# A change to a kernel

A Trainium2 kernel in raw Bass. Each change is traced through the code before it is run; then its result is given, and at the end why.

## The inputs

From the reference program:

~~~python
kernel_name = 'mk_conv_seq_d4_conv_nchw512_r2_ae8121'
~~~

The reference program's inputs, by name, type and shape:

~~~text
x: float32 [8, 256, 32, 32]
L0_conv_gn_scale: float32 [256]
L0_conv_gn_bias: float32 [256]
L0_conv_qkv_w: float32 [768, 256]
L0_conv_qkv_b: float32 [768]
L0_conv_proj_w: float32 [256, 256]
L0_conv_proj_b: float32 [256]
L1_conv_Wa: float32 [192, 256]
L1_conv_Wo: float32 [256, 128]
L1_conv_gamma: float32 [1]
L2_conv_gn_weight: float32 [256]
L2_conv_gn_bias: float32 [256]
L2_conv_qkv_weight: float32 [768, 256]
L2_conv_qkv_bias: float32 [768]
L2_conv_proj_weight: float32 [256, 256]
L2_conv_proj_bias: float32 [256]
L3_conv_gamma: float32 [256]
L3_conv_beta: float32 [256]
L3_conv_w_qkv: float32 [768, 256]
L3_conv_w_out: float32 [256, 256]
L3_conv_b_out: float32 [256]
~~~

## The kernel

This version passes the check below. Parts that the changes do not touch are left out, as marked.

~~~python
from contextlib import ExitStack
import concourse.bass as bass
from concourse import mybir
F32 = mybir.dt.float32
F32R = mybir.dt.float32r
BF16 = mybir.dt.bfloat16
ALU = mybir.AluOpType
ACT = mybir.ActivationFunctionType
AX_X = mybir.AxisListType.X
P = 128
B = 8
C = 256
N = 1024
T = C // P
HEADS = 8
DH = C // HEADS
HPT = P // DH
QW = 512
NQ = N // QW
KC = N // P
QT = QW // P
HC1 = 32
VC1 = C // 2
EPS = 1e-5
SCALE = float(DH) ** -0.5
SPLIT = 3 * DH
MAXROW = SPLIT
ROWS = MAXROW + 2 * HPT
SCORE_BANKS = 2
MAX_BANKS = 3
PROB_SLOTS = 4
POOLED = 7
LAST_PIECE = 28
ROW_SLOTS = 4
LAG = 2
STEPS = {1: KC // HPT, 2: KC, 3: KC}
MAXIMA = {1: QT * NQ, 2: HPT * QT * NQ, 3: HPT * QT * NQ}
COLS = {name: T * i for i, name in enumerate(
# ... lines 39 to 41 left out
CONST_COLS = 3 * P + T
def normalise(layer):
    return ([("stats", layer, t, i) for t in range(T) for i in range(NQ)]
            + [("norm", layer), ("side", layer, "mean"), ("affine", layer)])
def split_operand(layer, m):
    return [x for i in range(NQ) for x in (("side", layer, "qk", m, i), ("stack", layer, m, i))]
def side(layer, what, n):
    return [("side", layer, what, i) for i in range(n)]
def channel_attention(first):
    if first:
        return ([("load",)] + normalise(0) + [("side", 0, "rows")] + side(0, "turn", KC // 2))
    return ([("side", 0, "gram"), ("side", 0, "keys"), [("side", 0, "logits"), ("softmax0",)]]
            + [("side", 0, x) for x in ("attv", "attb", "projb", "mix")] + side(0, "out", T * NQ))
def before_layer1():
    return split_operand(1, 0) + side(1, "v", 2)
def after_layer1(rest=True):
    more = split_operand(2, 0) + split_operand(2, 1) + side(2, "v", KC // 2)
    return side(1, "out", T * NQ) + [("save",)] + normalise(2) + (more if rest else [])
def spread(first, last, pieces):
    return [(first + (last - first) * (2 * i + 1) // (2 * len(pieces)), x) for i, x in enumerate(pieces)]
def turn(opening, groups, closing=None):
    return opening, groups, closing
def group_sequence():
    end, after = LAST_PIECE, 13
    late2_qk = split_operand(2, 2) + split_operand(2, 3)
    out3 = side(3, "out", T * NQ) + [("store",)]
    late2 = [(2, 0, spread(0, after, late2_qk[:4]) + spread(after, end, late2_qk[4:] + out3))]
    late2_first = [(2, 0, spread(0, end, late2_qk))]
    def layer2(prior, following):
        a = (normalise(3) if prior else []) + [("reload",)] + (channel_attention(True) if following else [])
        q3 = split_operand(3, 0) + split_operand(3, 1) if prior else []
        v3 = side(3, "v", KC // 2) if prior else []
        c = channel_attention(False) if following else []
        return [(2, 1, spread(0, end, a)), (2, 2, spread(0, end, c[:3] + q3 + v3)), (2, 3, spread(0, end, c[3:]))]
    out2 = side(2, "out", T * NQ)
    layer1 = [(1, 0, []), (1, 1, [])]
    q3 = split_operand(3, 2) + split_operand(3, 3)
    early3 = [x for x in q3[:4] if x[0] == "side"]
    def gap(pieces):
        return (None, None, pieces)
    first = ([gap(channel_attention(True) + channel_attention(False) + before_layer1())] + layer1
             + [gap(after_layer1())] + late2_first)
    second = layer2(False, True) + [gap(out2 + before_layer1())] + layer1 + [gap(after_layer1())] + late2_first
    steady = (layer2(True, True)
              + [(3, 0, spread(0, 12, before_layer1()) + spread(after, end, out2), 14), (1, 0, []),
                 (1, 1, [(4, early3[0]), (6, early3[1])]),
                 (3, 1, spread(0, 12, [x for x in q3 if x not in early3]) + spread(after, end, after_layer1(False)), 15),
                 (3, 2, spread(0, end, split_operand(2, 0) + split_operand(2, 1) + side(2, "v", KC // 2))),
                 (3, 3, [])] + late2)
    rest3 = [(3, 1, []), (3, 2, []), (3, 3, []), gap(out3)]
    last2 = layer2(True, False) + [(3, 0, spread(0, after, q3[:4]) + spread(after, end, out2 + q3[4:]))] + rest3
    last3 = ([gap(normalise(3) + split_operand(3, 0) + split_operand(3, 1) + side(3, "v", KC // 2)),
              (3, 0, spread(0, end, q3))] + rest3)
    return [first, second, steady, last2, last3]
RUNS = [1, 1, B - 2, 1, 1]
STEADY = 2
def flat(pieces):
    return [x for piece in pieces for x in (piece if isinstance(piece, list) else [piece])]
def plans():
    out = []
    late = []
    divides = []
    def advance(plan, x):
        if x[0] == "values" and x[3] == 0:
            plan += divides
            divides.clear()
        plan.append(x)
        if x[0] == "finish":
            divides.extend(("divide",) + x[1:] + (i,) for i in range(QT))
    turns = group_sequence()
    for n, groups in enumerate(turns):
        plan = []
        for at, (layer, g, pieces, *first_max) in enumerate(groups):
            if layer is None:
                for x in late:
                    advance(plan, x)
                late = []
                plan += divides + flat(pieces)
                divides.clear()
                following = groups[at + 1] if at + 1 < len(groups) else (None, 0, [])
                if following[0] is not None:
                    plan += [("max", following[0], following[1], a) for a in range(MAXIMA[following[0]])]
                    plan += [("maxrow", following[0], following[1]), ("rowcopy", following[0], following[1])]
                continue
            if at + 1 < len(groups):
                following = groups[at + 1]
            else:
                following = turns[n + 1][0] if n + 1 < len(turns) else (None, 0, [])
            nxt = [("max", following[0], following[1], a) for a in range(MAXIMA[following[0]])] if following[0] else []
            slots = STEPS[layer] * 4
            first_max = first_max[0] if first_max else 0
            last_max = slots - ROW_SLOTS
            n_max = len(nxt)
            placed = 0
            pieces = sorted(pieces, key=lambda x: x[0])
            for s in range(STEPS[layer]):
                for j in range(4):
                    plan.append(("score", layer, g, s, j))
                    slot = 4 * s + j
                    due = n_max * max(0, min(slot, last_max) - first_max + 1) // (last_max - first_max + 1)
                    plan += nxt[placed:due]
                    placed = due
                    if divides:
                        plan.append(divides.pop(0))
                    if following[0] and slot == slots - ROW_SLOTS + 1:
                        plan.append(("maxrow", following[0], following[1]))
                    if following[0] and slot == slots - ROW_SLOTS + 2:
                        plan.append(("rowcopy", following[0], following[1]))
                    while pieces and pieces[0][0] <= 4 * s + j:
                        plan += flat([pieces.pop(0)[1]])
                late.append(("values", layer, g, s))
                if s == STEPS[layer] - 1:
                    plan += flat([x for _, x in pieces])
                    late.append(("finish", layer, g))
                while len([x for x in late if x[0] == "values"]) > LAG:
                    advance(plan, late.pop(0))
                    if late[0][0] == "finish":
                        advance(plan, late.pop(0))
        out.append(plan)
    assert not late
    return out
class Events:
    def __init__(self, all_plans, events_of, weight=lambda e: 1):
        self.rank, self.events, self.weight = [], [], weight
        for plan in all_plans:
            events = [x for e in plan for x in events_of(e)]
            self.events.append(events)
            rank, n = {}, 0
            for e in events:
                n += weight(e)
                rank[e] = n
            self.rank.append(rank)
        self.total = [sum(weight(e) for e in events) for events in self.events]
        self.start = [sum(self.total[j] * RUNS[j] for j in range(i)) for i in range(len(all_plans))]
        self.ahead = 0 if self.start[STEADY] else 1
    def number(self, turn, e):
        return self.start[turn.n] + self.events[turn.n].index(e)
    def events_before(self, turn, here):
        return sum(turn.place[e] < turn.place[here] for e in self.events[turn.n])
    def slot(self, turn, e):
        assert self.total[STEADY] % PROB_SLOTS == 0
        return self.number(turn, e) % PROB_SLOTS
class Turn:
    def __init__(self, eng, all_plans, n, used=()):
        self.eng, self.n, self.plan = eng, n, all_plans[n]
        self.place = {}
        for i, e in enumerate(self.plan):
            self.place[e] = i
        self.base, self.used = {}, set()
        if n == STEADY:
            name = eng.engine.name
            self.values = [eng.alloc_register(f"awaited{i}_{name}") for i in range(2)]
            for i, events in enumerate(used):
                self.base[events] = eng.alloc_register(f"before{i}_{name}")
                eng.reg_mov(self.base[events], events.start[n] + events.ahead)
    def value(self, events, more):
        if self.n != STEADY:
            return events.start[self.n] + events.ahead + more
        self.used.add(events)
        assert events in self.base, events.events[self.n][:3]
        if more == 0:
            return self.base[events]
        self.values.reverse()
        self.eng.reg_add(self.values[0], self.base[events], more)
        return self.values[0]
    def before(self, events):
        return self.value(events, 0)
    def after(self, events, e, less=0):
        return self.value(events, events.rank[self.n][e] - less)
    def until(self, events, here):
        n = sum(events.weight(e) for e in events.events[self.n] if self.place[e] < self.place[here])
        return self.value(events, n)
    def last(self, events, any_of, here, at=None):
        ranks = [events.rank[self.n][e] for e in any_of
                 if e in events.rank[self.n] and self.place[at or e] < self.place[here]]
        if ranks:
            return self.value(events, max(ranks))
        prior = [self.n - 1] + ([self.n] if self.n == STEADY else [])
        back = [events.total[i] - events.rank[i][e] for i in prior for e in any_of
                if i >= 0 and e in events.rank[i]]
        return self.value(events, -min(back)) if back else None
    def steps_back(self, starts, start, n):
        i = starts.events[self.n].index(start) - n
        if i >= 0:
            return starts.events[self.n][i]
        prior = [self.n - 1] + ([self.n] if self.n == STEADY else [])
        found = {starts.events[k][i] for k in prior if k >= 0}
        assert len(found) <= 1
        return found.pop() if found else None
    def end(self):
        assert self.used == set(self.base), [x.events[self.n][:2] for x in set(self.base) - self.used]
        for events, register in self.base.items():
            self.eng.reg_add(register, register, events.total[self.n])
def build(nc, x, wqk0T, wv0, wp0T, rows0, waT1, woT1, wqkv2T, wp2T, wqkv3T, wp3T, cols, consts, scratch, out):
    PLANS = plans()
    def when(test, weight=lambda e: 1):
        return Events(PLANS, lambda e: [e] if test(e) else [], weight)
    LOADS_X = when(lambda e: e[0] == "load", lambda e: 16)
    SAVES = when(lambda e: e[0] == "save", lambda e: 16)
    RELOADS = when(lambda e: e[0] == "reload", lambda e: 16)
    STORES = when(lambda e: e[0] == "store", lambda e: 16)
    SIDE = when(lambda e: e[0] in ("side", "maxrow"))
    MAXES = when(lambda e: e[0] == "max")
    SCORES = when(lambda e: e[0] == "score")
    VALUES = when(lambda e: e[0] == "values")
    GROUPS = when(lambda e: e[0] == "finish")
    MAXROWS = when(lambda e: e[0] == "maxrow")
    NORMS = when(lambda e: e[0] == "norm")
    SOFTMAX0 = when(lambda e: e[0] == "softmax0")
    PIECES = when(lambda e: e[0] == "side" and e[2] == "qk")
    STEP_STARTS = when(lambda e: e[0] == "score" and e[4] == 0)
    def adds(e):
        if e[0] != "values":
            return []
        _, layer, g, s = e
        tiles = range(HPT * s, HPT * (s + 1)) if layer == 1 else [s]
        return [("add", layer, g, a) for a in tiles if a and (layer == 1 or a < POOLED)]
    ADDS = Events(PLANS, adds)
    STACKED = [Events(PLANS, lambda e, s=s: [e] if e[0] == "stack" and e[-1] % 2 == s else [],
                      lambda e: 16 * (6 if e[1] == 1 else 3)) for s in range(2)]
    OWN = {"stats": 1, "norm": 2, "softmax0": 4, "maxrow": 2, "divide": 1}
    def own_steps(e):
        if e[0] == "affine":
            return 6 if e[1] == 0 else 3
        if e[0] == "side":
            return 1 if e[2] == "mean" else 0
        return OWN.get(e[0], 0)
    VSTEPS = when(own_steps, own_steps)
    ctx = ExitStack()
    with ctx:
        def sb(name, shape, dt=F32):
            return ctx.enter_context(nc.sbuf_tensor(name, shape, dt))
        def sem(name):
            return ctx.enter_context(nc.semaphore(name))
# ... lines 276 to 295 left out
        att = sb("att", [P, T, N])
        att1 = att[:, 1, :]
# ... lines 298 to 312 left out
        vT1 = products0[:, :, :, :].rearrange("p a t c -> p (a t c)").rearrange("p (k c) -> p k c", c=VC1)
        vT = {1: vT1, 2: vT2, 3: vT3}
# ... lines 315 to 323 left out
        Q = sb("Q", [P, HEADS, N], F32R)
        K = sb("K", [P, HEADS, N], F32R)
        Q1, K1 = Q[:, HPT, :], K[:, HPT, :]
        maxpart = sb("maxpart", [P, QT * HPT, NQ])
        negmax = sb("negmax", [P, QT * HPT])
        maxsplit = sb("maxsplit", [P, QT * HPT, 2], BF16)
        prob = [sb(f"prob{i}", [P, HPT, QW]) for i in range(PROB_SLOTS)]
        acc = sb("acc", [P, HPT, QW])
        rsum = sb("rsum", [P, QW])
        psum = ctx.enter_context(nc.psum_tensor("psum", [P, 8, QW], F32))
        score_bank = [psum[:, i, :] for i in range(SCORE_BANKS)]
        max_bank = [psum[:, SCORE_BANKS + i, :] for i in range(MAX_BANKS)]
        values_bank = psum[:, 5, :]
# ... lines 337 to 364 left out
        exp_done = sem("exp_done")
        prob_used = sem("prob_used")
        added = sem("added")
        values_done = sem("values_done")
        group_done = sem("group_done")
        turned = sem("turned")
        block = ctx.enter_context(nc.Block())
        SEMAPHORES = [
# ... lines 373 to 375 left out
            (stacked[0], STACKED[0]), (stacked[1], STACKED[1]), (l0_ready, SOFTMAX0), (l0_exp, SOFTMAX0),
            (l0T_ready, SOFTMAX0), (max_full, MAXES), (max_free, MAXES), (maxsplit_ready, MAXROWS),
            (score_full, SCORES), (exp_done, SCORES), (prob_used, VALUES), (added, ADDS), (values_done, GROUPS),
            (group_done, GROUPS)]
        def col(name, t=None):
            a = COLS[name]
            return cols_sb[:, a:a + T] if t is None else cols_sb[:, a + t:a + t + 1]
        def image(ap, b):
            return ap[b].rearrange("(t p) n -> p t n", p=P)
        LOADS = [(wqk0_sb, wqk0T), (wv0_sb, wv0), (wp_sb[0], wp0T), (wa1_sb, waT1), (wqkv_sb[2], wqkv2T),
                 (wp_sb[2], wp2T), (wqkv_sb[3], wqkv3T), (wp_sb[3], wp3T)]
        N_LOADS = len(LOADS) + 4
        def head_rows(j):
            return slice(DH * j, DH * (j + 1))
        def run(eng, program, used):
            for n in range(len(PLANS)):
                b = Turn(eng, PLANS, n, used)
                if n == STEADY:
                    with eng.Fori(n - 1, n - 1 + RUNS[n]) as number:
                        program(b, number)
                        b.end()
                else:
                    program(b, sum(RUNS[:n]) - 1)
        @block.sync
        def _(sp):
            for semaphore, events in SEMAPHORES:
                if events.ahead:
                    sp.sem_inc(semaphore, events.ahead)
            for dst, src in LOADS:
                sp.dma_start(dst[:, :, :], src.rearrange("(t p) o -> p t o", p=P)).then_inc(loaded, 16)
            sp.dma_start(wo1_sb[:, :], woT1).then_inc(loaded, 16)
            sp.dma_start(rows0_sb[:, :], rows0).then_inc(loaded, 16)
            sp.dma_start(cols_sb[:, :], cols).then_inc(loaded, 16)
            sp.dma_start(const_sb[:, :], consts).then_inc(loaded, 16)
            def program(b, number):
                for e in b.plan:
                    if e[0] == "load":
                        done = b.last(NORMS, [("norm", 2)], e)
                        if done is not None:
                            sp.wait_ge(h_ready, done)
                        sp.dma_start(xa[:, :, :], image(x, number + 1)).then_inc(x_loaded, 16)
                    elif e[0] == "save":
                        sp.wait_ge(side_free, b.after(SIDE, ("side", 1, "out", T * NQ - 1)))
                        sp.dma_start(image(scratch, number + 1), xa[:, :, :]).then_inc(saved, 16)
                    elif e[0] == "reload":
                        done = b.last(NORMS, [("norm", 3)], e)
                        if done is not None:
                            sp.wait_ge(h_ready, done)
                        sp.wait_ge(saved, b.last(SAVES, [("save",)], e))
                        sp.dma_start(xb[:, :, :], image(scratch, number)).then_inc(reloaded, 16)
                    elif e[0] == "stack":
                        _, layer, m, i = e
                        t, s, part = m // 2, m % 2, slice(i * QW, (i + 1) * QW)
                        low = b.after(PIECES, ("side", layer, "qk", m, i))
                        users = [(2, T * NQ - 1)] if layer == 1 else [(user, NQ * t + NQ - 1) for user in (2, 3)]
                        if layer != 1 and t == T - 1:
                            users.append((1, NQ - 1))
                        used = b.last(SCORES, [("score", user, g, STEPS[user] - 1, 3) for user, g in users], e)
                        if used is not None:
                            sp.wait_ge(score_full, used)
                        sp.wait_ge(lo_ready, low)
                        if layer == 1:
                            q, k = slice(0, HC1), slice(HC1, 2 * HC1)
                            for dst, r, src in ((Q1, 0, hi[i][q]), (Q1, 1, hi[i][q]), (Q1, 2, lo[i][q]),
                                                (K1, 0, hi[i][k]), (K1, 1, lo[i][k]), (K1, 2, hi[i][k])):
                                sp.dma_start(dst[DH * r:DH * (r + 1), part].bitcast(F32),
                                             src.bitcast(F32)).then_inc(stacked[i], 16)
                        else:
                            dst = (Q, K)[s]
                            for r, src in enumerate((hi[i], hi[i], lo[i]) if s == 0 else (hi[i], lo[i], hi[i])):
                                sp.dma_start(dst[DH * r:DH * (r + 1), HPT * t:HPT * (t + 1), part].bitcast(F32),
                                             src[:, :].bitcast(F32)).then_inc(stacked[i], 16)
                    elif e[0] == "store":
                        sp.wait_ge(side_free, b.after(SIDE, ("side", 3, "out", T * NQ - 1)))
                        sp.dma_start(image(out, number - 1), hb[:, :, :]).then_inc(stored, 16)
            run(sp, program, [NORMS, SIDE, SCORES, PIECES, SAVES])
            sp.wait_ge(stored, STORES.ahead + 16 * B)
        @block.gpsimd
        def _(pool):
            pool.memset(K[MAXROW:ROWS, :, :].bitcast(F32), 0.0).then_inc(kones, 1)
            for j in range(HPT):
                for t in range(T):
                    pool.wait_ge(kones, 1 + 2 * (T * j + t))
                    pool.memset(K[MAXROW:MAXROW + 2 * j + 2, HPT * t + j, :].bitcast(F32), 1.0).then_inc(kones, 1)
                    pool.wait_ge(kones, 2 + 2 * (T * j + t))
                    pool.memset(K[MAXROW:MAXROW + max(2 * j, 1), HPT * t + j, :].bitcast(F32),
                                0.0 if j else 1.0).then_inc(kones, 1)
            pool.wait_ge(set_up, 4)
            def program(b, number):
                for e in b.plan:
                    if e[0] == "affine":
                        pool.wait_ge(var_ready, b.after(NORMS, ("norm", e[1])))
                        pool.tensor_tensor(rstd[:, :], gvar[:, :], half_power[:, :], ALU.pow).then_inc(rstd_ready, 1)
                    elif e[0] == "values":
                        _, layer, g, s = e
                        slot, before = prob[VALUES.slot(b, e)], prob[VALUES.slot(b, e) - 1]
                        for add in adds(e):
                            a = add[3]
                            j = a % HPT if layer == 1 else HPT - 1
                            pool.wait_ge(exp_done, b.last(SCORES, [("score", layer, g, s, j)], e))
                            if layer == 1:
                                total, this, first = acc[:, 0, :], slot[:, j, :], slot[:, 0, :]
                            else:
                                total, this, first = acc[:, :, :], slot[:, :, :], before[:, :, :]
                            if a == 1:
                                pool.wait_ge(values_done, b.until(GROUPS, e))
                            else:
                                pool.wait_ge(added, b.after(ADDS, add, 1))
                            pool.tensor_tensor(total, first if a == 1 else total, this, ALU.add).then_inc(added, 1)
            run(pool, program, [NORMS, SCORES, GROUPS, ADDS])
        @block.scalar
        def _(act):
            act.wait_ge(loaded, 16 * N_LOADS)
            act.activation(ident_bf[:, :], const_sb[:, IDENT:IDENT + P], ACT.Identity).then_inc(set_up, 1)
            def program(b, number):
                for e in b.plan:
# ... lines 492 to 534 left out
                    elif e[0] == "softmax0":
                        act.wait_ge(l0_ready, b.after(SOFTMAX0, e))
                        act.activation(l0[:, :, :], l0[:, :, :], ACT.Exp, scale=SCALE).then_inc(l0_exp, 1)
                    elif e[0] in ("maxrow", "rowcopy"):
                        _, layer, g = e
                        if e[0] == "maxrow":
                            act.wait_ge(side_full, b.after(SIDE, e))
                        if layer == 1:
                            if e[0] == "rowcopy":
# ... lines 544 to 549 left out
                                           side_bank[MAXROW:ROWS, :].unsqueeze(1).broadcast_to([2 * HPT, half, QW]))
                            if e[0] == "rowcopy":
                                ins.then_inc(side_free, 1)
                    elif e[0] == "score":
                        _, layer, g, s, j = e
                        start = ("score", layer, g, s, 0)
                        if j == 0:
                            lead = STEP_STARTS.start[b.n] - VALUES.start[b.n]
                            used = lead + STEP_STARTS.events[b.n].index(start) + 1 - PROB_SLOTS
                            if VALUES.start[b.n] + used > 0:
                                act.wait_ge(prob_used, b.value(VALUES, used))
                            old = b.steps_back(STEP_STARTS, start, PROB_SLOTS)
                            if old is not None:
                                _, old_layer, old_g, old_s, _ = old
                                a = HPT * old_s + HPT - 1 if old_layer == 1 else max(1, old_s)
                                if old_layer == 1 or old_s < POOLED:
                                    at = ("values", old_layer, old_g, old_s if old_layer == 1 else a)
                                    act.wait_ge(added, b.last(ADDS, [("add", old_layer, old_g, a)], e, at))
                        act.wait_ge(score_full, b.after(SCORES, e))
                        act.activation(prob[STEP_STARTS.slot(b, start)][:, j, :],
                                       score_bank[(SCORES.rank[b.n][e] - 1) % SCORE_BANKS], ACT.Exp,
                                       scale=1.0 if layer == 1 else SCALE).then_inc(exp_done, 1)
            run(act, program, [NORMS, STORES, SIDE, STACKED[0], STACKED[1], SOFTMAX0, SCORES, VALUES, ADDS])
        @block.vector
        def _(dve):
            dve.wait_ge(loaded, 16 * N_LOADS)
# ... lines 576 to 580 left out
            def program(b, number):
                for e in b.plan:
                    steps = [0]
                    def own(ins):
                        steps[0] += 1
                        ins.then_inc(vstep, 1)
                        dve.wait_ge(vstep, b.after(VSTEPS, e, own_steps(e) - steps[0]))
# ... lines 588 to 631 left out
                    elif e[0] == "side":
# ... lines 633 to 660 left out
                        elif what == "out":
# ... lines 662 to 679 left out
                            if i == T * NQ - 1:
                                dve.wait_ge(side_free, b.after(SIDE, e))
                    elif e[0] == "max":
                        _, layer, g, a = e
                        dve.wait_ge(max_full, b.after(MAXES, e))
                        bank = max_bank[(MAXES.rank[b.n][e] - 1) % MAX_BANKS]
                        dve.tensor_reduce(maxpart[:, a // NQ, a % NQ:a % NQ + 1], bank, AX_X,
                                          ALU.max).then_inc(max_free, 1)
                    elif e[0] == "maxrow":
                        _, layer, g = e
                        n = MAXIMA[layer] // NQ
                        dve.wait_ge(max_free, b.after(MAXES, ("max", layer, g, MAXIMA[layer] - 1)))
                        own(dve.tensor_reduce(negmax[:, 0:n], maxpart[:, 0:n, :], AX_X, ALU.max, negate=True))
                        rows = b.last(SIDE, [x for plan in PLANS for x in plan if x[0] == "maxrow"], e)
                        if rows is not None:
                            dve.wait_ge(side_free, rows)
                        own(dve.tensor_copy(maxsplit[:, 0:n, 0], negmax[:, 0:n]))
                        dve.tensor_tensor(maxsplit[:, 0:n, 1], negmax[:, 0:n], maxsplit[:, 0:n, 0],
                                          ALU.subtract).then_inc(maxsplit_ready, 1)
                    elif e[0] == "divide":
                        _, layer, g, i = e
                        if i == 0:
                            dve.wait_ge(values_done, b.last(GROUPS, [("finish", layer, g)], e))
                        part = slice(i * P, (i + 1) * P)
                        own(dve.reciprocal(rsum[:, part], sums_bank[:, part]))
                        dst = att1 if layer == 1 else att[:, g // NQ, :]
                        ins = dve.tensor_tensor(dst[:, (g % NQ) * QW + i * P:(g % NQ) * QW + (i + 1) * P],
                                                values_bank[:, part], rsum[:, part], ALU.mult)
                        if i == QT - 1:
                            ins.then_inc(group_done, 1)
                    assert steps[0] == own_steps(e), (e, steps)
            run(dve, program, [LOADS_X, VSTEPS, NORMS, SIDE, SOFTMAX0, PIECES, RELOADS, MAXES, GROUPS])
        @block.tensor
        def _(pe):
# ... lines 714 to 723 left out
            def program(b, number):
                for e in b.plan:
# ... lines 726 to 865 left out
                    elif e[0] == "score":
                        _, layer, g, s, j = e
                        r = SCORES.rank[b.n][e]
                        if r > SCORE_BANKS:
                            pe.wait_ge(exp_done, b.after(SCORES, e, SCORE_BANKS))
                        elif SCORES.start[b.n]:
                            pe.wait_ge(exp_done, b.before(SCORES))
                        if s == 0 and j == 0:
                            pe.wait_ge(side_free, b.last(SIDE, [("maxrow", layer, g)], e))
                        if layer == 1:
                            kt = HPT * s + j
# ... lines 877 to 880 left out
                            right = Q[0:ROWS, HPT * t + j, qc * QW:(qc + 1) * QW]
                        pe.matmul(score_bank[(r - 1) % SCORE_BANKS], left, right,
                                  start=True, stop=True).then_inc(score_full, 1)
                    elif e[0] == "values":
                        _, layer, g, s = e
                        slot = prob[VALUES.slot(b, e)]
                        if s == 0 and GROUPS.start[b.n] + GROUPS.events_before(b, e):
                            pe.wait_ge(group_done, b.until(GROUPS, e))
                        pe.wait_ge(exp_done, b.last(SCORES, [("score", layer, g, s, 3)], e))
                        if layer == 1:
                            for j in range(HPT):
                                kt = HPT * s + j
                                ins = pe.matmul(values_bank, vT1[:, kt, :], slot[:, j, :],
                                                start=(kt == 0), stop=(kt == KC - 1))
                        else:
                            for j in range(HPT):
                                head = HPT * (g // NQ) + j
                                ins = pe.matmul(values_bank[head_rows(j), :], vT[layer][:, s, head * DH:(head + 1) * DH],
                                                slot[:, j, :], start=(s == 0), stop=(s == KC - 1),
                                                tile_position=(0, DH * j))
                            if s >= POOLED:
                                for j in range(HPT):
                                    ins = pe.matmul(sums_bank[head_rows(j), :], ones[:, 0:DH], slot[:, j, :],
                                                    start=(s == POOLED), stop=False, tile_position=(0, DH * j))
                        ins.then_inc(prob_used, 1)
                    elif e[0] == "finish":
                        _, layer, g = e
                        add = ("add", layer, g, (KC if layer == 1 else POOLED) - 1)
                        at = ("values", layer, g, STEPS[1] - 1 if layer == 1 else POOLED - 1)
                        pe.wait_ge(added, b.last(ADDS, [add], e, at))
                        if layer == 1:
                            ins = pe.matmul(sums_bank, ones[:, :], acc[:, 0, :], start=True, stop=True)
                        else:
                            for j in range(HPT):
                                ins = pe.matmul(sums_bank[head_rows(j), :], ones[:, 0:DH], acc[:, j, :],
                                                start=(POOLED == KC), stop=True, tile_position=(0, DH * j))
                        ins.then_inc(values_done, 1)
            run(pe, program, [SIDE, NORMS, SOFTMAX0, GROUPS, MAXES, STACKED[0], STACKED[1], MAXROWS, SCORES, ADDS])
def kernel(**inputs):
# ... lines 920 to 923 left out
    def column(v):
        return v.reshape(T, P).T
    def beside(v):
        return v.reshape(T, HPT, DH, -1).transpose(0, 2, 1, 3).reshape(v.shape)
    def qkv(w):
        return np.concatenate([beside(w[:C]), beside(w[C:2 * C]), w[2 * C:]]).T
# ... lines 930 to 936 left out
        for at, width in ((MEAN8, C // 32), (MEAN32, C // 8)):
# ... lines 938 to 949 left out
    args = {k: nc.dram_tensor(f"in_{k}", v.shape, F32, kind="ExternalInput").ap() for k, v in arrays.items()}
    scratch = nc.dram_tensor("scratch", (B, C, N), F32, kind="Internal").ap()
    out = nc.dram_tensor("out_0", (B, C, N), F32, kind="ExternalOutput").ap()
# ... lines 953 to 956 left out
~~~

## The check

Each version is built for the chip and then run in the instruction-level simulator with its race detector on. The run must end, and the outputs must be finite and agree with the reference within bounds. A version can fail by a data race, a semaphore race, a deadlock, NaN or inf, wrong values, a read of memory that it has not written, or a refusal by the build. The simulator fills memory that was never written with NaN and refuses most reads of bytes that still belong to an earlier tile.

## Change 1, to the kernel above

~~~diff
--- before.py
+++ after.py
@@ -30,9 +30,10 @@
 MAX_BANKS = 3
 PROB_SLOTS = 4
 POOLED = 7
+AFTER_FINISH = 17
 LAST_PIECE = 28
-ROW_SLOTS = 4
-LAG = 2
+ROW_SLOTS = 3
+LAG = 2 * HPT
 STEPS = {1: KC // HPT, 2: KC, 3: KC}
 MAXIMA = {1: QT * NQ, 2: HPT * QT * NQ, 3: HPT * QT * NQ}
 COLS = {name: T * i for i, name in enumerate(
@@ -49,7 +50,7 @@
     return [("side", layer, what, i) for i in range(n)]
 def channel_attention(first):
     if first:
-        return ([("load",)] + normalise(0) + [("side", 0, "rows")] + side(0, "turn", KC // 2))
+        return (normalise(0) + [("side", 0, "rows")] + side(0, "turn", KC // 2))
     return ([("side", 0, "gram"), ("side", 0, "keys"), [("side", 0, "logits"), ("softmax0",)]]
             + [("side", 0, x) for x in ("attv", "attb", "projb", "mix")] + side(0, "out", T * NQ))
 def before_layer1():
@@ -59,16 +60,16 @@
     return side(1, "out", T * NQ) + [("save",)] + normalise(2) + (more if rest else [])
 def spread(first, last, pieces):
     return [(first + (last - first) * (2 * i + 1) // (2 * len(pieces)), x) for i, x in enumerate(pieces)]
-def turn(opening, groups, closing=None):
-    return opening, groups, closing
 def group_sequence():
-    end, after = LAST_PIECE, 13
+    after = AFTER_FINISH
+    end = LAST_PIECE
     late2_qk = split_operand(2, 2) + split_operand(2, 3)
     out3 = side(3, "out", T * NQ) + [("store",)]
     late2 = [(2, 0, spread(0, after, late2_qk[:4]) + spread(after, end, late2_qk[4:] + out3))]
     late2_first = [(2, 0, spread(0, end, late2_qk))]
     def layer2(prior, following):
-        a = (normalise(3) if prior else []) + [("reload",)] + (channel_attention(True) if following else [])
+        a = (([("load",)] if following else []) + (normalise(3) if prior else []) + [("reload",)]
+             + (channel_attention(True) if following else []))
         q3 = split_operand(3, 0) + split_operand(3, 1) if prior else []
         v3 = side(3, "v", KC // 2) if prior else []
         c = channel_attention(False) if following else []
@@ -77,16 +78,21 @@
     layer1 = [(1, 0, []), (1, 1, [])]
     q3 = split_operand(3, 2) + split_operand(3, 3)
     early3 = [x for x in q3[:4] if x[0] == "side"]
+    out1 = after_layer1(False)
     def gap(pieces):
         return (None, None, pieces)
-    first = ([gap(channel_attention(True) + channel_attention(False) + before_layer1())] + layer1
+    first = ([gap([("load",)] + channel_attention(True) + channel_attention(False) + before_layer1())] + layer1
              + [gap(after_layer1())] + late2_first)
     second = layer2(False, True) + [gap(out2 + before_layer1())] + layer1 + [gap(after_layer1())] + late2_first
     steady = (layer2(True, True)
-              + [(3, 0, spread(0, 12, before_layer1()) + spread(after, end, out2), 14), (1, 0, []),
-                 (1, 1, [(4, early3[0]), (6, early3[1])]),
-                 (3, 1, spread(0, 12, [x for x in q3 if x not in early3]) + spread(after, end, after_layer1(False)), 15),
-                 (3, 2, spread(0, end, split_operand(2, 0) + split_operand(2, 1) + side(2, "v", KC // 2))),
+              + [(3, 0, spread(0, 12, before_layer1()) + spread(after, end, out2),
+                  [(3, 1, 12, 0, 12), (1, 0, 8, 14, 21), (1, 0, None, 22, 22), (1, 1, 8, 23, 29)]),
+                 (1, 0, [], [(1, 1, None, 2, 2), (3, 1, 10, 0, 7)]),
+                 (1, 1, [(3, early3[0]), (6, early3[1])], [(3, 1, 10, 0, 4), (3, 1, None, 6, 6)]),
+                 (3, 1, spread(0, 12, [x for x in q3 if x not in early3]) + spread(after, end, out1[:-1]),
+                  [(3, 2, 32, 15, 28), (3, 2, None, 30, 30)]),
+                 (3, 2, [(0, out1[-1])]
+                  + spread(3, end, split_operand(2, 0) + split_operand(2, 1) + side(2, "v", KC // 2))),
                  (3, 3, [])] + late2)
     rest3 = [(3, 1, []), (3, 2, []), (3, 3, []), gap(out3)]
     last2 = layer2(True, False) + [(3, 0, spread(0, after, q3[:4]) + spread(after, end, out2 + q3[4:]))] + rest3
@@ -101,64 +107,57 @@
     out = []
     late = []
     divides = []
-    def advance(plan, x):
-        if x[0] == "values" and x[3] == 0:
-            plan += divides
-            divides.clear()
+    def advance(plan):
+        x = late.pop(0)
         plan.append(x)
-        if x[0] == "finish":
-            divides.extend(("divide",) + x[1:] + (i,) for i in range(QT))
+        if x[0] == "values" and x[3] == STEPS[x[1]] - 1:
+            plan += [("finish",) + x[1:3], ("evacuate",) + x[1:3]]
+            divides.extend(("divide",) + x[1:3] + (i,) for i in range(QT))
     turns = group_sequence()
     for n, groups in enumerate(turns):
         plan = []
-        for at, (layer, g, pieces, *first_max) in enumerate(groups):
+        sought = {}
+        def seek(layer, g, count):
+            first = sought.get((layer, g), 0)
+            sought[layer, g] = first + count
+            return [("max", layer, g, a) for a in range(first, first + count)]
+        for at, (layer, g, pieces, *maxima) in enumerate(groups):
+            following = groups[at + 1] if at + 1 < len(groups) else turns[n + 1][0] if n + 1 < len(turns) else (None,)
             if layer is None:
-                for x in late:
-                    advance(plan, x)
-                late = []
+                while late:
+                    advance(plan)
                 plan += divides + flat(pieces)
                 divides.clear()
-                following = groups[at + 1] if at + 1 < len(groups) else (None, 0, [])
-                if following[0] is not None:
-                    plan += [("max", following[0], following[1], a) for a in range(MAXIMA[following[0]])]
-                    plan += [("maxrow", following[0], following[1]), ("rowcopy", following[0], following[1])]
+                if following[0] is not None and at + 1 < len(groups):
+                    plan += seek(*following[:2], MAXIMA[following[0]])
+                    plan += [("maxrow",) + following[:2], ("rowcopy",) + following[:2]]
                 continue
-            if at + 1 < len(groups):
-                following = groups[at + 1]
-            else:
-                following = turns[n + 1][0] if n + 1 < len(turns) else (None, 0, [])
-            nxt = [("max", following[0], following[1], a) for a in range(MAXIMA[following[0]])] if following[0] else []
-            slots = STEPS[layer] * 4
-            first_max = first_max[0] if first_max else 0
-            last_max = slots - ROW_SLOTS
-            n_max = len(nxt)
-            placed = 0
+            slots = STEPS[layer] * HPT
+            if maxima:
+                maxima = maxima[0]
+            elif following[0] is not None:
+                maxima = [following[:2] + (MAXIMA[following[0]], 0, slots - ROW_SLOTS - 1),
+                          following[:2] + (None, slots - 2, slots - 2)]
             pieces = sorted(pieces, key=lambda x: x[0])
-            for s in range(STEPS[layer]):
-                for j in range(4):
-                    plan.append(("score", layer, g, s, j))
-                    slot = 4 * s + j
-                    due = n_max * max(0, min(slot, last_max) - first_max + 1) // (last_max - first_max + 1)
-                    plan += nxt[placed:due]
-                    placed = due
-                    if divides:
-                        plan.append(divides.pop(0))
-                    if following[0] and slot == slots - ROW_SLOTS + 1:
-                        plan.append(("maxrow", following[0], following[1]))
-                    if following[0] and slot == slots - ROW_SLOTS + 2:
-                        plan.append(("rowcopy", following[0], following[1]))
-                    while pieces and pieces[0][0] <= 4 * s + j:
-                        plan += flat([pieces.pop(0)[1]])
-                late.append(("values", layer, g, s))
-                if s == STEPS[layer] - 1:
-                    plan += flat([x for _, x in pieces])
-                    late.append(("finish", layer, g))
-                while len([x for x in late if x[0] == "values"]) > LAG:
-                    advance(plan, late.pop(0))
-                    if late[0][0] == "finish":
-                        advance(plan, late.pop(0))
+            for slot in range(slots):
+                s, j = slot // HPT, slot % HPT
+                plan.append(("score", layer, g, s, j))
+                late.append(("values", layer, g, s) if j == HPT - 1 else ("value", layer, g, s, j))
+                for to_layer, to_g, count, low, high in maxima:
+                    if count is None:
+                        if slot in (low, low + 1):
+                            plan.append((("maxrow", "rowcopy")[slot - low], to_layer, to_g))
+                    elif low <= slot <= high:
+                        due = [count * (x - low) // (high - low + 1) for x in (slot, slot + 1)]
+                        plan += seek(to_layer, to_g, due[1] - due[0])
+                if divides and slot % 2 == 0:
+                    plan.append(divides.pop(0))
+                while pieces and (pieces[0][0] <= slot or slot == slots - 1):
+                    plan += flat([pieces.pop(0)[1]])
+                while len(late) > LAG:
+                    advance(plan)
         out.append(plan)
-    assert not late
+    assert not late and not divides
     return out
 class Events:
     def __init__(self, all_plans, events_of, weight=lambda e: 1):
@@ -324,7 +323,8 @@
         Q = sb("Q", [P, HEADS, N], F32R)
         K = sb("K", [P, HEADS, N], F32R)
         Q1, K1 = Q[:, HPT, :], K[:, HPT, :]
-        maxpart = sb("maxpart", [P, QT * HPT, NQ])
+        maxpart = {layer: sb(f"maxpart{layer}", [P, QT * HPT, NQ]) for layer in (1, 2)}
+        maxpart[3] = maxpart[2]
         negmax = sb("negmax", [P, QT * HPT])
         maxsplit = sb("maxsplit", [P, QT * HPT, 2], BF16)
         prob = [sb(f"prob{i}", [P, HPT, QW]) for i in range(PROB_SLOTS)]
@@ -366,6 +366,7 @@
         prob_used = sem("prob_used")
         added = sem("added")
         values_done = sem("values_done")
+        evacuated = sem("evacuated")
         group_done = sem("group_done")
         turned = sem("turned")
         block = ctx.enter_context(nc.Block())
@@ -376,7 +377,7 @@
             (stacked[0], STACKED[0]), (stacked[1], STACKED[1]), (l0_ready, SOFTMAX0), (l0_exp, SOFTMAX0),
             (l0T_ready, SOFTMAX0), (max_full, MAXES), (max_free, MAXES), (maxsplit_ready, MAXROWS),
             (score_full, SCORES), (exp_done, SCORES), (prob_used, VALUES), (added, ADDS), (values_done, GROUPS),
-            (group_done, GROUPS)]
+            (evacuated, GROUPS), (group_done, GROUPS)]
         def col(name, t=None):
             a = COLS[name]
             return cols_sb[:, a:a + T] if t is None else cols_sb[:, a + t:a + t + 1]
@@ -550,6 +551,11 @@
                                            side_bank[MAXROW:ROWS, :].unsqueeze(1).broadcast_to([2 * HPT, half, QW]))
                             if e[0] == "rowcopy":
                                 ins.then_inc(side_free, 1)
+                    elif e[0] == "evacuate":
+                        _, layer, g = e
+                        act.wait_ge(values_done, b.after(GROUPS, ("finish", layer, g)))
+                        dst = att1 if layer == 1 else att[:, g // NQ, :]
+                        act.copy(dst[:, (g % NQ) * QW:(g % NQ + 1) * QW], values_bank).then_inc(evacuated, 1)
                     elif e[0] == "score":
                         _, layer, g, s, j = e
                         start = ("score", layer, g, s, 0)
@@ -569,7 +575,7 @@
                         act.activation(prob[STEP_STARTS.slot(b, start)][:, j, :],
                                        score_bank[(SCORES.rank[b.n][e] - 1) % SCORE_BANKS], ACT.Exp,
                                        scale=1.0 if layer == 1 else SCALE).then_inc(exp_done, 1)
-            run(act, program, [NORMS, STORES, SIDE, STACKED[0], STACKED[1], SOFTMAX0, SCORES, VALUES, ADDS])
+            run(act, program, [GROUPS, NORMS, STORES, SIDE, STACKED[0], STACKED[1], SOFTMAX0, SCORES, VALUES, ADDS])
         @block.vector
         def _(dve):
             dve.wait_ge(loaded, 16 * N_LOADS)
@@ -683,13 +689,13 @@
                         _, layer, g, a = e
                         dve.wait_ge(max_full, b.after(MAXES, e))
                         bank = max_bank[(MAXES.rank[b.n][e] - 1) % MAX_BANKS]
-                        dve.tensor_reduce(maxpart[:, a // NQ, a % NQ:a % NQ + 1], bank, AX_X,
+                        dve.tensor_reduce(maxpart[layer][:, a // NQ, a % NQ:a % NQ + 1], bank, AX_X,
                                           ALU.max).then_inc(max_free, 1)
                     elif e[0] == "maxrow":
                         _, layer, g = e
                         n = MAXIMA[layer] // NQ
                         dve.wait_ge(max_free, b.after(MAXES, ("max", layer, g, MAXIMA[layer] - 1)))
-                        own(dve.tensor_reduce(negmax[:, 0:n], maxpart[:, 0:n, :], AX_X, ALU.max, negate=True))
+                        own(dve.tensor_reduce(negmax[:, 0:n], maxpart[layer][:, 0:n, :], AX_X, ALU.max, negate=True))
                         rows = b.last(SIDE, [x for plan in PLANS for x in plan if x[0] == "maxrow"], e)
                         if rows is not None:
                             dve.wait_ge(side_free, rows)
@@ -698,13 +704,12 @@
                                           ALU.subtract).then_inc(maxsplit_ready, 1)
                     elif e[0] == "divide":
                         _, layer, g, i = e
+                        part = slice(i * P, (i + 1) * P)
+                        dst = (att1 if layer == 1 else att[:, g // NQ, :])[:, (g % NQ) * QW:(g % NQ + 1) * QW]
                         if i == 0:
-                            dve.wait_ge(values_done, b.last(GROUPS, [("finish", layer, g)], e))
-                        part = slice(i * P, (i + 1) * P)
+                            dve.wait_ge(evacuated, b.last(GROUPS, [("finish", layer, g)], e))
                         own(dve.reciprocal(rsum[:, part], sums_bank[:, part]))
-                        dst = att1 if layer == 1 else att[:, g // NQ, :]
-                        ins = dve.tensor_tensor(dst[:, (g % NQ) * QW + i * P:(g % NQ) * QW + (i + 1) * P],
-                                                values_bank[:, part], rsum[:, part], ALU.mult)
+                        ins = dve.tensor_tensor(dst[:, part], dst[:, part], rsum[:, part], ALU.mult)
                         if i == QT - 1:
                             ins.then_inc(group_done, 1)
                     assert steps[0] == own_steps(e), (e, steps)
@@ -881,33 +886,37 @@
                             right = Q[0:ROWS, HPT * t + j, qc * QW:(qc + 1) * QW]
                         pe.matmul(score_bank[(r - 1) % SCORE_BANKS], left, right,
                                   start=True, stop=True).then_inc(score_full, 1)
-                    elif e[0] == "values":
-                        _, layer, g, s = e
-                        slot = prob[VALUES.slot(b, e)]
-                        if s == 0 and GROUPS.start[b.n] + GROUPS.events_before(b, e):
-                            pe.wait_ge(group_done, b.until(GROUPS, e))
-                        pe.wait_ge(exp_done, b.last(SCORES, [("score", layer, g, s, 3)], e))
+                    elif e[0] in ("value", "values"):
+                        layer, g, s = e[1:4]
+                        j = e[4] if e[0] == "value" else HPT - 1
+                        slot = prob[VALUES.slot(b, ("values", layer, g, s))]
+                        if s == 0 and j == 0 and GROUPS.start[b.n] + GROUPS.events_before(b, e):
+                            pe.wait_ge(evacuated, b.until(GROUPS, e))
+                        pe.wait_ge(exp_done, b.last(SCORES, [("score", layer, g, s, j)], e))
                         if layer == 1:
-                            for j in range(HPT):
-                                kt = HPT * s + j
-                                ins = pe.matmul(values_bank, vT1[:, kt, :], slot[:, j, :],
-                                                start=(kt == 0), stop=(kt == KC - 1))
+                            kt = HPT * s + j
+                            ins = pe.matmul(values_bank, vT1[:, kt, :], slot[:, j, :],
+                                            start=(kt == 0), stop=(kt == KC - 1))
                         else:
-                            for j in range(HPT):
-                                head = HPT * (g // NQ) + j
-                                ins = pe.matmul(values_bank[head_rows(j), :], vT[layer][:, s, head * DH:(head + 1) * DH],
-                                                slot[:, j, :], start=(s == 0), stop=(s == KC - 1),
-                                                tile_position=(0, DH * j))
-                            if s >= POOLED:
+                            head = HPT * (g // NQ) + j
+                            ins = pe.matmul(values_bank[head_rows(j), :], vT[layer][:, s, head * DH:(head + 1) * DH],
+                                            slot[:, j, :], start=(s == 0), stop=(s == KC - 1),
+                                            tile_position=(0, DH * j))
+                        if e[0] == "values":
+                            if layer != 1 and s >= POOLED:
+                                if s == POOLED and GROUPS.start[b.n] + GROUPS.events_before(b, e):
+                                    pe.wait_ge(group_done, b.until(GROUPS, e))
                                 for j in range(HPT):
                                     ins = pe.matmul(sums_bank[head_rows(j), :], ones[:, 0:DH], slot[:, j, :],
                                                     start=(s == POOLED), stop=False, tile_position=(0, DH * j))
-                        ins.then_inc(prob_used, 1)
+                            ins.then_inc(prob_used, 1)
                     elif e[0] == "finish":
                         _, layer, g = e
                         add = ("add", layer, g, (KC if layer == 1 else POOLED) - 1)
                         at = ("values", layer, g, STEPS[1] - 1 if layer == 1 else POOLED - 1)
                         pe.wait_ge(added, b.last(ADDS, [add], e, at))
+                        if (layer == 1 or POOLED == KC) and GROUPS.start[b.n] + GROUPS.events_before(b, e):
+                            pe.wait_ge(group_done, b.until(GROUPS, e))
                         if layer == 1:
                             ins = pe.matmul(sums_bank, ones[:, :], acc[:, 0, :], start=True, stop=True)
                         else:
~~~

### Trace

1. The diff, hunk by hunk.
 - Constants: AFTER_FINISH = 17, ROW_SLOTS 4→3, LAG 2→8 (HPT = 4).
 - `channel_attention(True)` loses `("load",)`. `layer2` now puts it first, before `normalise(3)` and `("reload",)`; the first turn's gap keeps it in front. Touches xa, `x_loaded`, `saved`.
 - `steady`: explicit maxima lists, early3 at slots 3 and 6, and the affine of layer 2 moved to (3,2) slot 0.
 - `plans()`: per-head `value` items, `finish` and `evacuate` after the last `values`, divides on even slots, `seek` for maxima.
 - `maxpart` split by layer.
 - New semaphore `evacuated` with GROUPS; ACT copies values_bank to att; GROUPS joins ACT's list.
 - DVE divides att in place after `evacuated`.
 - PE: per-head value matmuls, `evacuated` before values_bank reuse, `group_done` before sums_bank reuse.

2. Lag and prob slots. Each slot appends one item to `late`, and with LAG = 8 item k leaves at slot k+8. Step S-4 ends at slot 4S-13 and leaves at 4S-5, before score step S at slot 4S, so ACT's `prob_used` wait has a PE producer earlier in the plan. Group item 31 leaves at slot 7 of the next 32-slot group. `finish` and `evacuate` follow there, with divides at 8, 10, 12 and 14. This closes.

3. Layer 1 groups have 8 slots. finish(3,0) lands at (1,0) slot 7, with its divides at (1,1) slots 0, 2, 4, 6. finish(1,0) at (1,1) slot 7 waits `group_done` for (3,0), whose divides are already placed. In the first turn's gap, finish(1,1) precedes the divides of (1,0) in the plan. Could that block? DVE has no item for values, finish or evacuate, so it reaches the divides of (1,0), which need only `evacuated` for (1,0). No cycle.

4. Banks. values_bank is rewritten after `evacuated, b.until(GROUPS, e)`, and sums_bank after `group_done` at s == POOLED = 7 or at a layer 1 finish. ACT reads values_bank after `values_done`, which PE raises on the finish matmul; the Trainium skill's tensor engine page says matmuls complete in program order. ACT may read PSUM and write SBUF fp32. One att reader, out2 at (3,0) slots 18, 21, 23, 26, follows the divides of (2,3) at 8..14 and precedes finish(3,0) on PE. These close.

5. Maxima counts: (3,1) gets 12+10+10 = 32, (1,0) 8, (1,1) 8, (3,2) 32. maxpart[1] is filled for (1,0) in slots 14..21, read by maxrow at 22 and refilled from 23. The reduction goes through `own`, which waits. maxpart[2] holds (3,1) until (1,1) slot 6, and (3,2) starts at (3,1) slot 15. The added buffer is 16·2·4 = 128 bytes per partition. This closes.

6. xa. Its DMAs on SP are `sp.dma_start(image(scratch, number + 1), xa[:, :, :]).then_inc(saved, 16)`, which reads xa, and `sp.dma_start(xa[:, :, :], image(x, number + 1))`, which writes it. Does anything order the save's read before the next load's write?
 - Old second turn, layer2(False, True): `[("reload",)] + channel_attention(True)`, so reload, then load. reload runs `sp.wait_ge(saved, b.last(SAVES, [("save",)], e))` on SP. The load issued after it inherited that wait.
 - New second turn: load, reload, normalise(0), and so on. Before the load SP runs only `sp.wait_ge(h_ready, b.last(NORMS, [("norm", 2)], e))`.

7. Can norm 2 stand in for the save? The first turn's order is side(1,"out") ×4, save, normalise(2). norm 2 is counted by `h_ready` and comes from compute engines. For it to cover the save, one of them would have to wait on `saved`. SAVES appears in SP's run list only: `run(sp, program, [NORMS, SIDE, SCORES, PIECES, SAVES])`. The lists for pool, ACT, DVE and PE omit it, and `value` asserts list membership in the steady turn. So h_ready says nothing of the save.

8. Other SP waits between save and load: in the stack events, `score_full` and `lo_ready`, both compute counters; `side_free` precedes the save. `stacked` counts other DMAs, later ones of SP's queue. Does sharing SP's queue help? The Trainium skill's DMA page says that two DMAs through one engine are not ordered and that completion is not FIFO per issuing engine; the completion semaphore is the ordering an author has. It does grant that an earlier descriptor on the same ring has finished reading once a later one completes, but that does not bound the later write's start. The same xa bytes are read by save 0 and written by the second turn's load with no `saved` wait between. Every steady trip repeats it.

9. Remaining place: side_bank. Eight banks: scores 0-1, maxima 2-4, values 5, leaving side and sums. rowcopy reads `side_bank[MAXROW:ROWS, :]` and only then raises side_free. Does any side piece fall between a maxrow and its rowcopy? Default lists of 32-slot groups use slots 30/31 with pieces up to 28. (3,0) uses 22/23, and the out2 pieces at 21 and 23 fall outside the interval. (1,0) has no pieces. In (1,1) maxrow(3,1) is at slot 6 and rowcopy at 7, while early3[1] is at slot 6, appended after the maxima. The old schedule had maxrow 5, rowcopy 6 and pieces 4 and 6, outside the interval.

10. Result of that order: PE issues maxrow, then the qk piece. If PE waits for side_free of maxrow, only ACT's rowcopy supplies it. ACT's list contains STACKED, which points to ACT filling hi or lo at the qk event, so ACT would wait for the qk result before reaching rowcopy. That is a cycle in the steady turn. The PE and ACT lines for qk are left out, so this is likely rather than shown.

11. Ranking. The xa overlap rests on printed lines, holds on every schedule, and is met in the second turn, before the steady turn where the side_bank cycle would stop the run. The forecast is a data race on xa between the save's read and the moved load's write, with a hang as the next candidate if same-queue DMAs are taken as ordered.

Verdict before the run: it fails with a data race (chance of passing: 10 in 100).

### Result

The version deadlocked.

~~~text
DeadlockException: Deadlock detected!
simulate(): machine quiescent with 16 timeline(s) still parked — deadlock:
  Core 0: PE waits for ACT, ACT waits for PE.
  The program has branches, so an instruction said to be still to come may never run.
  Core 0: PE is stuck at I-10980 (Matmult, kernel.py:817): side_free (Sem115) is 130 and must be >= 131. ACT I-1969 (TensorCopy, kernel.py:513) adds 1 on each pass of its loop, and ACT is stuck in that loop at I-2557; 116 more instructions would add to it.
  Core 0: ACT is stuck at I-2557 (Activation, kernel.py:530): side_full (Sem114) is 131 and must be >= 132. PE I-9410 (Matmult, kernel.py:738) adds 1 on each pass of its loop, and PE is stuck in that loop at I-10980; 116 more instructions would add to it.
  Core 0: PL is stuck at I-838 (TensorTensor, kernel.py:485): values_done (Sem130) is 13 and must be >= 14. PE I-9400 (Matmult, kernel.py:924) adds 1 on each pass of its loop, and PE is st
~~~

## Trying a fix

Step 10 found this. PE at I-10980, likely the layer 3 qk piece, wants `side_free` 131, which only ACT's `rowcopy` of (3,1) adds. ACT, at I-2557, wants `side_full` 132 from that same piece. `values_done` at 13 puts the stop in steady group (1,1), before its slot 7.

~~~diff
--- before.py
+++ after.py
@@ -89,5 +89,5 @@
                   [(3, 1, 12, 0, 12), (1, 0, 8, 14, 21), (1, 0, None, 22, 22), (1, 1, 8, 23, 29)]),
                  (1, 0, [], [(1, 1, None, 2, 2), (3, 1, 10, 0, 7)]),
-                 (1, 1, [(3, early3[0]), (6, early3[1])], [(3, 1, 10, 0, 4), (3, 1, None, 6, 6)]),
+                 (1, 1, [(3, early3[0]), (5, early3[1])], [(3, 1, 10, 0, 4), (3, 1, None, 6, 6)]),
                  (3, 1, spread(0, 12, [x for x in q3 if x not in early3]) + spread(after, end, out1[:-1]),
                   [(3, 2, 32, 15, 28), (3, 2, None, 30, 30)]),
~~~

At slot 5 the piece is planned after `early3[0]` and before `maxrow` at 6, so `rowcopy` at 7 is the next user of side_bank on every engine. The other `maxrow`/`rowcopy` pairs have no side piece between them, and all counts come from the plan. The main risk is the moved load of xa: the run passed it twice without a reported race, and a later write on one ring follows an earlier read, but a spread over other engines would not be ordered by the ring. Chance of passing: 82 in 100.

The patched version passed the check.

The pass confirms that moving `early3[1]` from slot 6 to slot 5 breaks the cycle; the patched version was not run on a chip. The patch cures the fault: it adds no wait and gives up no part of the change, only one slot of the piece's place. It rests on left-out qk lines, marked likely. The load of xa still has no `saved` wait of its own, and one could be added there.

## Why change 1 failed

The deciding rule is the code's: a side event needs its predecessor's `side_free`, and a maxrow's comes only with its rowcopy, so no side piece whose result ACT waits for may stand between the two. In the starting kernel rowcopy shared slot 6 with the piece but was appended before it. A chip would hang too: the cycle is made of semaphore waits in program order, and the Trainium skill's page on debugging hangs names unsatisfiable waits as a cause.

The trace in hindsight. Steps 9 and 10 found the piece between maxrow and rowcopy and the cycle, but step 11 put it behind the `xa` overlap of steps 6 to 8, which it called present on every schedule. The missing `saved` wait is real in the printed lists: SP alone names SAVES. What was assumed is that the checker would report a race there. Step 8 held that the ring's order does not bound the later write. Within one ring, a later packet's write does come after an earlier packet's read; across engines nothing is ordered.

The stop lay in the first steady trip, beyond the second turn's load and that trip's own load, and no race was raised. The patched version keeps the same load order and passed, so the checker accepts it. Whether the chip is safe there is not settled by these runs.

Step 10 could have been made firmer by counting SIDE from `group_sequence`: 42 events in the first turn, 90 after the second, then `early3[0]` = 130, maxrow(3,1) = 131 and `early3[1]` = 132, with `ins.then_inc(side_free, 1)` under `if e[0] == "rowcopy"` as the only release of a maxrow printed.

To carry over. When a schedule of events shared by in-order engines is rearranged, list every event placed between the two halves of a split handshake (here maxrow and rowcopy), including ties within one slot. If one of them uses the same full/free pair, weigh that cycle above a DMA overlap on one queue whose verdict depends on how the checker orders reads.
